# A change to a kernel

A Trainium2 kernel in raw Bass. Each change is traced through the code before it is run; then its result is given, and at the end why.

## The inputs

From the reference program:

~~~python
kernel_name = 'mk_cond_resid_d2_seqx_r8_0d1b16'
~~~

The reference program's inputs, by name, type and shape:

~~~text
x: float32 [8, 128, 512]
itok_Bx16_0_63: int32 [8, 16]
itok_B_207_1644: int32 [8]
itok_B_0_7: int32 [8]
L0_cond_Wq: float32 [4096, 512]
L0_cond_Wk: float32 [1024, 512]
L0_cond_Wv: float32 [1024, 512]
L0_cond_Wo: float32 [512, 4096]
L0_cond_q_norm_w: float32 [128]
L0_cond_k_norm_w: float32 [128]
L0_cond_k_cache: float32 [64, 32, 8, 128]
L0_cond_v_cache: float32 [64, 32, 8, 128]
L1_cond_W: float32 [512, 512]
L1_cond_Wr: float32 [8, 512]
L1_cond_A: float32 [8, 16, 512]
L1_cond_B: float32 [8, 512, 16]
~~~

## The kernel

This version passes the check below. Parts that the changes do not touch are left out, as marked.

~~~python
from contextlib import ExitStack
import numpy as np
import concourse.bass as bass
from concourse import mybir
F32 = mybir.dt.float32
F32R = mybir.dt.float32r
BF16 = mybir.dt.bfloat16
I32 = mybir.dt.int32
U32 = mybir.dt.uint32
ALU = mybir.AluOpType
ACT = mybir.ActivationFunctionType
AX_X = mybir.AxisListType.X
P = 128
B = 8
S = 128
HID = 512
D = 128
HALF = D // 2
HK = 8
REP = 4
PAGES, PSIZE, NPP = 64, 32, 16
L = PSIZE * NPP
KEYS = L + S
KT = KEYS // P
CT = L // P
KH = KEYS // 2
KC = HID // P
QW = REP * D
WW = QW + 2 * D
NH = REP + 1
# ... lines 31 to 35 left out
HB = B // 2
SCALE = 1.0 / float(np.sqrt(D))
NORM_EPS = 1e-6
# ... lines 39 to 43 left out
C_IDENT = C_INVF + HALF
# ... lines 45 to 49 left out
I_LEN = I_BLOCK + B * CT
I_LANG = I_LEN + B
I_END = I_LANG + B
TWO_PI = 2.0 * np.pi
TWO_PI_A = round(TWO_PI * 2**12) / 2**12
TWO_PI_B = float(np.float32(TWO_PI - TWO_PI_A))
PI_BELOW = 3.1415925
UNITS = ["Q", "O", "T0", "T1", "Y", "T2", "QT", "KTC", "KV", "KTN", "T3", "TN"]
NU = len(UNITS)
NBANK = 4
SPLITS = KC + 2
# ... lines 61 to 72 stand in the diff
WARM = 20
TURN_X = {(B - 1, "QT"): 3, (B - 1, "KTC"): 4, (B - 1, "KTN"): 5}
SECOND = {(G - 2, "Q"): (0, 0), (G - 2, "KV"): (0, 1), (G - 1, "Q"): (1, 0), (G - 1, "KV"): (1, 1)}
def attention_lora(nc, xT, x, wqkv, wo, kv, normw, kpos, consts, ints, w1, wB, out):
    with ExitStack() as ctx:
        def sb(name, shape, dt=F32):
            return ctx.enter_context(nc.sbuf_tensor(name, shape, dt))
        def sem(name):
            return ctx.enter_context(nc.semaphore(name))
        xt_hi, xt_lo = sb("xt_hi", [P, 2, KC * S], F32R), sb("xt_lo", [P, 2, KC * S], F32R)
        w_raw = sb("w_raw", [P, RING, WP])
        w_hi, w_lo = sb("w_hi", [P, 2, KC * WW], F32R), sb("w_lo", [P, 2, KC * WW], F32R)
        wo_raw = sb("wo_raw", [P, RING, OP])
        wo_hi, wo_lo = sb("wo_hi", [P, 2, REP * HID], F32R), sb("wo_lo", [P, 2, REP * HID], F32R)
        xsplit = nc.dram_tensor("xsplit", (B, P, 2, KC * S), F32).ap()
        kv_raw = sb("kv_raw", [P, 2, CT, 2 * D])
        y = sb("y", [P, B, HID])
        mask = sb("mask", [P, B, KEYS], BF16)
        cos = sb("cos", [P, B, HALF])
        sin = sb("sin", [P, B, D])
        cst = sb("cst", [P, C_END])
        cin = sb("cin", [P, I_END], I32)
        nw = sb("nw", [P, NH, D])
        raw = sb("raw", [P, 2, WW])
        wr = sb("wr", [P, NH, D])
        u = sb("u", [P, NH, D])
        rot = sb("rot", [P, NH, D])
        m2 = sb("m2", [P, NH, D])
# ... lines 101 to 109 left out
        sumsq = sb("sumsq", [P, NH])
        meansq = sb("meansq", [P, NH])
        rstd = sb("rstd", [P, NH])
        mhalf = sb("mhalf", [P, NH])
# ... lines 114 to 132 left out
        def head_weights(h):
            return (w_hi[:, h % 2, :].rearrange("p (k n) -> p k n", k=KC),
                    w_lo[:, h % 2, :].rearrange("p (k n) -> p k n", k=KC))
        def split_cols(g):
            if 2 <= g < HB:
                return w_hi[:, 1, (g + 2) * KC * S:(g + 3) * KC * S], w_lo[:, 1, (g + 2) * KC * S:(g + 3) * KC * S]
            return xt_hi[:, g % 2, :], xt_lo[:, g % 2, :]
        def xt_tile(part, g, k):
            return split_cols(g)[part][:, k * S:(k + 1) * S]
        def final_x(b):
            if b < 2:
                return wo_hi[:, 0, (b + 1) * HID:(b + 2) * HID], wo_lo[:, 0, (b + 1) * HID:(b + 2) * HID]
            if b < 6:
                return w_hi[:, 1, b * KC * S:(b + 1) * KC * S], w_lo[:, 1, b * KC * S:(b + 1) * KC * S]
            return xt_hi[:, b % 2, :], xt_lo[:, b % 2, :]
        def w_piece(n):
            return slice(n % B * (WP if n < (HK - 1) * B else WP1), (n % B + 1) * (WP if n < (HK - 1) * B else WP1))
        def wo_piece(n):
            return slice(n % B * OP, (n % B + 1) * OP)
        def first_w(k):
            return (wr, u, rot, m2)[k][:].rearrange("p h d -> p (h d)")[:, 0:QW]
        first_kv = w_raw[:].rearrange("p r n -> p (r n)")[:, 0:KC * 2 * D].rearrange("p (k n) -> p k n", k=KC)
        first_wo = y[:, HB:B, :].rearrange("p b h -> p (b h)")
# ... lines 156 to 162 stand in the diff
        s_wraw = [sem(f"w_piece{n}_landed") for n in range(RING)]
        s_woraw = [sem(f"wo_piece{n}_landed") for n in range(RING)]
        s_xkept = [sem("split_x_even_kept"), sem("split_x_odd_kept")]
        s_xback = [sem("split_x_even_back"), sem("split_x_odd_back")]
        s_kv = [sem("kv0_landed"), sem("kv1_landed")]
        pe_q, pe_kv, pe_qt, pe_ktc, pe_ktn = sem("pe_q"), sem("pe_kv"), sem("pe_qt"), sem("pe_ktc"), sem("pe_ktn")
        pe_s, pe_t, pe_tn, pe_o, pe_y = sem("pe_s"), sem("pe_t"), sem("pe_tn"), sem("pe_o"), sem("pe_y")
        pe_xt, pe_ar, pe_half, pe_ht, pe_out = sem("pe_xt"), sem("pe_ar"), sem("pe_half"), sem("pe_ht"), sem("pe_out")
        a_xhi, a_whi, a_wohi = sem("a_xhi"), sem("a_whi"), sem("a_wohi")
        a_sincos, a_exp, a_q, a_kv, a_sq = sem("a_sincos"), sem("a_exp"), sem("a_q"), sem("a_kv"), sem("a_sq")
        a_qt, a_ktc, a_ktn, a_pt, a_norm, a_o = sem("a_qt"), sem("a_ktc"), sem("a_ktn"), sem("a_pt"), sem("a_norm"), sem("a_o")
        a_vhi, a_table, a_h, a_ge, a_ht = sem("a_vhi"), sem("a_table"), sem("a_h"), sem("a_ge"), sem("a_ht")
        d_tab, d_xlo, d_wlo, d_wolo, d_rows = sem("d_tab"), sem("d_xlo"), sem("d_wlo"), sem("d_wolo"), sem("d_rows")
        d_mask, d_bias, d_ang, d_ss, d_u, d_m2 = sem("d_mask"), sem("d_bias"), sem("d_ang"), sem("d_ss"), sem("d_u"), sem("d_m2")
        d_qt, d_ktc, d_ktn, d_max, d_pt = sem("d_qt"), sem("d_ktc"), sem("d_ktn"), sem("d_max"), sem("d_pt")
        d_recip, d_olo, d_y = sem("d_recip"), sem("d_olo"), sem("d_y")
# ... lines 179 to 184 stand in the diff
        def wait(eng, s, g, per=1, nth=None):
            count = g * per + (per if nth is None else nth)
            if g >= 0:
                eng.wait_ge(s, count)
# ... lines 189 to 199 left out
        def turned(s, unit):
            return TURN_X.get((s - (G - B), unit))
        def wait_bank(pe, s, unit):
            n = UNITS.index(unit)
            while True:
# ... lines 205 to 210 left out
                if turned(s, UNITS[n]) is not None:
                    pe.wait_ge(d_xlo, B + turned(s, UNITS[n]) + 1)
# ... lines 213 to 236 left out
        def base_half(b, half):
            return (halves_bank(b, 1)[:, 0:HID - WLH], slice(WLH, HID)) if half else (halves_bank(b, 0)[:, 0:WLH], slice(0, WLH))
        def expert_bank(b):
            return halves_bank(b, 1)[:, HID - WLH:WLH]
        def result_bank(b):
# ... lines 242 to 259 stand in the diff
                for part in range(2):
                    sp.dma_start(xsplit[c, :, part, :], split_cols(c)[part].bitcast(F32)).then_inc(s_xkept[c % 2], 16)
            def fetch_x(g):
                sp.wait_ge(pe_kv, g - 1)
                if g < B + 2:
                    sp.wait_ge(s_xkept[g % 2], 32 * (B // 2))
                sp.dma_start(xt_hi[:, g % 2, :].bitcast(F32), xsplit[g % B, :, 0, :]).then_inc(s_xback[g % 2], 16)
                sp.dma_start(xt_lo[:, g % 2, :].bitcast(F32), xsplit[g % B, :, 1, :]).then_inc(s_xback[g % 2], 16)
            def natural_x(half):
                sp.wait_ge(d_xlo, (half + 1) * HB)
                for j in range(HB):
                    sp.dma_start(y[:, half * HB + j, :], x[half * HB + j]).then_inc(s_y[j], 16)
            def w_load(n):
                sp.wait_ge(d_wlo, SPLITS + max(0, n - RING + 1))
                src = wqkv[n // B + 1] if n < (HK - 1) * B else w1
                c = w_piece(n)
                sp.dma_start(w_raw[:, n % RING, 0:c.stop - c.start], src[:, c]).then_inc(s_wraw[n % RING], 16)
            def wo_load(n):
                if n == 0:
                    sp.wait_ge(d_mask, B)
                if n >= RING:
                    sp.wait_ge(d_wolo, REP + n - RING + 1)
                src = wo[n // B + 1] if n < (HK - 1) * B else wB
                sp.dma_start(wo_raw[:, n % RING, :], src[:, wo_piece(n)]).then_inc(s_woraw[n % RING], 16)
            def first_queries(k):
                sp.dma_start(first_w(k), w0[:, k, 0:QW]).then_inc(s_w0[k], 16)
# ... lines 286 to 299 stand in the diff
            keep_x(1)
            for s in range(G):
                if s == 0:
# ... lines 303 to 314 stand in the diff
                    natural_x(1)
                if s + 1 in WO_MID:
                    wo_load(WO_MID[s + 1])
                for n in WO_AT.get(s + 1, ()):
# ... lines 319 to 321 left out
            for b in range(B):
                sp.wait_ge(d_fin, b + 1)
                sp.dma_start(out[b], y[:, b, :]).then_inc(s_out, 16)
            sp.wait_ge(s_out, 16 * B)
        @block.gpsimd
        def _(pool):
            nc.gpsimd.memset(mhalf[:], -0.5).then_inc(p_init, 1)
            nc.gpsimd.memset(top[:], 0.0).then_inc(p_init, 1)
            def gather(g):
                pool.wait_ge(d_rows, 1)
                nc.gpsimd.tensor_scalar(rows[:, g % B, :], rows[:, g % B, :], float(PAGES * PSIZE), None,
                                        ALU.add).then_inc(p_rows, 1)
            def gather_dma(g):
                wait(pool, p_rows, g)
                wait(pool, pe_ktc, g - 2)
                wait(pool, p_v, g - 2, 2)
                for t in range(CT):
                    pool.indirect_dma_start(kv_raw[:, g % 2, t, :], None, kv[:, :],
                                            bass.IndirectOffsetOnAxis(rows[:, g % B, t:t + 1], 0)
                                            ).then_inc(s_kv[g % 2], 16)
            def inverse_norms(g):
                wait(pool, d_ss, g)
                if g == 1:
# ... lines 345 to 351 stand in the diff
                wait(pool, pe_ktn, g - 1)
                nc.gpsimd.tensor_tensor(rot[:].rearrange("p h (t d) -> p (h t) d", t=2),
                                        u[:].rearrange("p h (t d) -> p (h t) d", t=2),
                                        cos[:, g % B, :].unsqueeze(1).to_broadcast([P, 2 * NH, HALF]),
                                        ALU.mult).then_inc(p_m1, 1)
            def step(s):
# ... lines 358 to 364 stand in the diff
                    times_cosine(g1)
                    wait(pool, p_m1, g1 - 1)
                    wait(pool, d_m2, g1)
                    for a, c in ((0, HALF), (HALF, 0)):
                        nc.gpsimd.tensor_tensor(rot[:, :, a:a + HALF], rot[:, :, a:a + HALF],
                                                m2[:, :, c:c + HALF], ALU.add).then_inc(p_rot, 1)
                if has(s):
                    cached, new = kv_raw[:, s % 2, :, D:2 * D], raw[:, s % 2, QW + D:WW]
                    wait(pool, a_vhi, s, 2)
                    nc.gpsimd.tensor_tensor(v_lo[:, 0:CT, :], cached, v_hi[:, 0:CT, :].bitcast(F32), ALU.subtract).then_inc(p_v, 1)
                    nc.gpsimd.tensor_tensor(v_lo[:, CT, :], new, v_hi[:, CT, :].bitcast(F32), ALU.subtract).then_inc(p_v, 1)
                    if has(s + 2):
                        gather(s + 2)
                        gather_dma(s + 2)
# ... lines 379 to 402 stand in the diff
                    wait(act, pe_q, B * (h - 1) - 1)
                elif n % B == 1:
                    wait(act, pe_kv, B * (h - 1) - 1)
                elif n == B - 3:
# ... lines 407 to 411 left out
                nc.scalar.activation(w_hi[:, h % 2, c], w_raw[:, n % RING, 0:c.stop - c.start], ACT.Copy).then_inc(a_whi, 1)
            def wo_split(n):
# ... lines 414 to 417 left out
                nc.scalar.activation(wo_hi[:, h % 2, wo_piece(n)], wo_raw[:, n % RING, :], ACT.Copy).then_inc(a_wohi, 1)
            def first_wo_split(h):
                if h == 0:
                    act.wait_ge(s_wo0, 16)
                c = slice(h * HID, (h + 1) * HID)
                nc.scalar.activation(wo_hi[:, 0, c], first_wo[:, c], ACT.Copy).then_inc(a_wohi, 1)
            def expert_products(b):
# ... lines 425 to 430 left out
                elif b < B - 2:
                    act.wait_ge(d_base, 2 * b + 1)
                nc.scalar.activation(hflat[:, b * ER:(b + 1) * ER], expert_bank(b)[:, 0:ER], ACT.Copy).then_inc(a_h, 1)
            def sines():
                act.wait_ge(d_ang, 1)
                ang = ps[:, 0, 0:B * HALF].rearrange("p (b d) -> p b d", b=B)
                nc.scalar.activation(sin[:, :, 0:HALF], ang, ACT.Sin).then_inc(a_sincos, 1)
            def cosines():
                absang = ps[:, 1, 0:B * HALF].rearrange("p (b d) -> p b d", b=B)
                nc.scalar.activation(cos[:], absang, ACT.Sin, bias=halfpi[:, 0:1], scale=-1.0).then_inc(a_sincos, 1)
            def turn_x(s, unit):
                c = turned(s, unit)
                if c is not None:
                    act.wait_ge(pe_xt, c + 1)
                    nc.scalar.activation(final_x(c)[0], bank(unit), ACT.Copy).then_inc(a_xhi, 1)
            def final_turn(c):
# ... lines 447 to 451 left out
                nc.scalar.activation(final_x(c)[0], final_turn_bank(c), ACT.Copy).then_inc(a_xhi, 1)
            def queries(g):
                wait(act, pe_q, g)
                wait(act, d_u, g - 2)
                nc.scalar.activation(raw[:, g % 2, 0:QW], query_bank(g), ACT.Copy).then_inc(a_q, 1)
            def keys_values(g):
                wait(act, pe_kv, g)
                wait(act, p_v, g - 2, 2)
                nc.scalar.activation(raw[:, g % 2, QW:WW], keys_values_bank(g)[:, 0:2 * D], ACT.Copy).then_inc(a_kv, 1)
            def squares(g):
                wait(act, a_kv, g)
                wait(act, a_q, g)
                wait(act, d_m2, g - 1)
# ... lines 465 to 467 left out
                elif g == 1:
                    act.wait_ge(d_cos, 1)
                nc.scalar.activation((wr if g == 0 else u)[:].rearrange("p h d -> p (h d)"), raw[:, g % 2, 0:QW + D],
                                     ACT.Square).then_inc(a_sq, 1)
            def turned_queries(g):
                wait(act, pe_qt, g)
                nc.scalar.activation(qt_hi[:], bank("QT"), ACT.Copy).then_inc(a_qt, 1)
            def cached_keys(g):
                wait(act, pe_ktc, g)
                nc.scalar.activation(kt_hi[:, 0:L], bank("KTC"), ACT.Copy).then_inc(a_ktc, 1)
            def new_keys(g):
                wait(act, pe_ktn, g)
                nc.scalar.activation(kt_hi[:, L:KEYS], bank("KTN")[:, 0:S], ACT.Copy).then_inc(a_ktn, 1)
            def step(s):
                g1, g2 = s + 1, s + 2
# ... lines 483 to 486 left out
                def norm(h):
                    wait(act, d_recip, s, 4, h + 1)
                    nc.scalar.activation(ps[:, h, :], ps[:, h, :], ACT.Copy, scale=recip[:, s % 2, h:h + 1]).then_inc(a_norm, 1)
                def probs(h):
                    wait(act, pe_t, s, 4, h + 1)
                    nc.scalar.activation(pt_hi[:, 0:CT, h, :], bank(f"T{h}").rearrange("p (t q) -> p t q", t=CT),
                                         ACT.Copy).then_inc(a_pt, 1)
                if has(g1):
                    if s > 0:
# ... lines 496 to 503 stand in the diff
                    exps(1)
                    norm(1)
                if s == G:
                    expert_products(2)
                if has(g2):
                    queries(g2)
                if has(s) and s >= G - HB + 1:
                    final_turn(s - (G - HB + 1))
                if has(s):
                    if HB <= s + 3 < B:
                        split_x(s + 3)
                    exps(2)
                    norm(2)
                if has(s - 1):
                    wait(act, pe_o, s - 1)
                    wait(act, pe_y, s - 2)
                    nc.scalar.activation(o_hi[:], bank("O"), ACT.Copy).then_inc(a_o, 1)
                if has(s):
                    probs(0)
                    wait_kv(act, s)
                    wait(act, a_kv, s)
# ... lines 525 to 530 stand in the diff
                        w_split(W_MID[s])
                    if s in WO_MID:
# ... lines 533 to 542 stand in the diff
                for n in W_AT.get(s, ()):
                    w_split(n)
                if has(g1):
                    new_keys(g1)
                for n in WO_AT.get(s, ()):
                    wo_split(n)
                for unit in ("QT", "KTC", "KV", "KTN"):
                    turn_x(s, unit)
                if has(s):
# ... lines 552 to 557 stand in the diff
            nc.scalar.activation(unused[:], mhalf[:, 0:1], ACT.Sin).then_inc(a_table, 1)
            wh = head_weights(0)[0]
            def first_kv_high(c):
                act.wait_ge(s_w0kv[c], 16)
                k = slice(c * KC // 2, (c + 1) * KC // 2)
# ... lines 563 to 591 stand in the diff
                act.wait_ge(d_gd, c + 1)
                nc.scalar.activation(ge[:, c * HB:(c + 1) * HB], gd[:, c * HB:(c + 1) * HB], ACT.Exp).then_inc(a_ge, 1)
            def gated(c):
                act.wait_ge(pe_ht, c + 1)
                nc.scalar.activation(pt_hi[:, c, :, :].rearrange("p h q -> p (h q)"), ps_w[:, c, :], ACT.Copy).then_inc(a_ht, 1)
# ... lines 597 to 608 left out
        def _(dve):
            def low(out_ap, full, hi):
                return nc.vector.tensor_tensor(out_ap, full, hi.bitcast(F32), ALU.subtract)
            def w_split(n):
                dve.wait_ge(a_whi, SPLITS + n + 1)
                h, c = n // B + 1, w_piece(n)
                low(w_lo[:, h % 2, c], w_raw[:, n % RING, 0:c.stop - c.start], w_hi[:, h % 2, c]).then_inc(d_wlo, 1)
            def wo_split(n):
                dve.wait_ge(a_wohi, REP + n + 1)
                h, c = n // B + 1, wo_piece(n)
                low(wo_lo[:, h % 2, c], wo_raw[:, n % RING, :], wo_hi[:, h % 2, c]).then_inc(d_wolo, 1)
            def first_wo_split(h):
                dve.wait_ge(a_wohi, h + 1)
                c = slice(h * HID, (h + 1) * HID)
# ... lines 623 to 629 stand in the diff
                                            ALU.mult).then_inc(d_mask, 1)
            def biases():
                for b in range(B):
                    nc.vector.tensor_scalar(lang_bias[:, b, :], cst[:, C_EXPERT:C_ROW], langf[:, b:b + 1], LANG_BIAS,
                                            ALU.is_equal, ALU.mult).then_inc(d_bias, 1)
            def biased(b):
                dve.wait_ge(pe_ar, b + 1)
                nc.vector.tensor_tensor(logits[:, b, :], expert_bank(b)[:, ER:ER + E], lang_bias[:, b, :],
                                        ALU.add).then_inc(d_lg, 1)
            def add_half(b, half):
                if half == 0 and b < 2:
                    dve.wait_ge(pe_half, b + 1)
                product, cols = base_half(b, half)
                nc.vector.tensor_tensor(y[:, b, cols], product, y[:, b, cols], ALU.add).then_inc(d_base, 1)
# ... lines 644 to 646 left out
            def final_turn(c):
                dve.wait_ge(a_xhi, B + c + 1)
                low(final_x(c)[1], final_turn_bank(c), final_x(c)[0]).then_inc(d_xlo, 1)
            def turn_x(s, unit):
                c = turned(s, unit)
                if c is not None:
                    dve.wait_ge(a_xhi, B + c + 1)
                    low(final_x(c)[1], bank(unit), final_x(c)[0]).then_inc(d_xlo, 1)
            def sums_of_squares(g):
                wait(dve, a_sq, g)
                wait(dve, p_rstd, g - 1)
                nc.vector.tensor_reduce(sumsq[:], (wr if g == 0 else u)[:], AX_X, ALU.add).then_inc(d_ss, 1)
# ... lines 659 to 664 stand in the diff
                                        ALU.mult).then_inc(d_m2, 1)
            def turned_queries(g):
                wait(dve, a_qt, g)
                low(qt_lo[:], bank("QT"), qt_hi[:]).then_inc(d_qt, 1)
            def cached_keys(g):
                wait(dve, a_ktc, g)
                low(kt_lo[:, 0:L], bank("KTC"), kt_hi[:, 0:L]).then_inc(d_ktc, 1)
            def new_keys(g):
                wait(dve, a_ktn, g)
                low(kt_lo[:, L:KEYS], bank("KTN")[:, 0:S], kt_hi[:, L:KEYS]).then_inc(d_ktn, 1)
            def step(s):
                g1, b = s + 1, s % B
                def halves(keys):
                    return keys.rearrange("p (c k) -> p c k", c=2)
                def rowmax(h):
# ... lines 680 to 683 left out
                    nc.vector.tensor_tensor_reduce(out=halves(ps[:, h, :]), in0=ps_s[:, h % 2, :, 0:KH], in1=halves(mask[:, b, :]),
                                                   scale=-SCALE, scalar=3.0e38, op0=ALU.add, op1=ALU.min,
                                                   accum_out=negmax[:, s % 2, h:h + 1]).then_inc(d_max, 1)
                def over_sum(h):
                    wait(dve, a_exp, s, 4, h + 1)
                    wait(dve, a_norm, s - 2, 4)
                    nc.vector.reciprocal(recip[:, s % 2, h:h + 1], rowsum[:, s % 2, h:h + 1]).then_inc(d_recip, 1)
                def probs(h):
# ... lines 692 to 703 stand in the diff
                    add_half(s - (G - 2), 0)
# ... lines 705 to 712 stand in the diff
                    wo_split(n)
# ... lines 714 to 720 stand in the diff
                    wait(dve, p_wr, g1 - 1)
# ... lines 722 to 728 stand in the diff
                if has(s - 1):
                    wait(dve, a_o, s - 1)
                    low(o_lo[:], bank("O"), o_hi[:]).then_inc(d_olo, 1)
                if s == G:
                    biased(3)
                    add_base(3)
                    dve.wait_ge(p_init, 2)
# ... lines 736 to 742 left out
                if has(s):
                    rowmax(3)
                    probs(0)
# ... lines 746 to 751 stand in the diff
                    wait(dve, pe_y, s - 1)
                    yb = y[:, (s - 1) % B, :]
                    nc.vector.tensor_tensor(yb, bank("Y"), yb, ALU.add).then_inc(d_y, 1)
# ... lines 755 to 779 stand in the diff
                    biased(s - (G - 2))
                    add_half(s - (G - 2), 1)
                for unit in ("QT", "KTC", "KTN"):
                    turn_x(s, unit)
                if has(s):
                    probs(3)
                    wait(dve, a_pt, s, 5)
                    low(pt_lo[:, CT, :, :].rearrange("p h q -> p (h q)"), bank("TN"),
                        pt_hi[:, CT, :, :].rearrange("p h q -> p (h q)")).then_inc(d_pt, 1)
# ... lines 789 to 791 left out
            def tab(ins):
                ins.then_inc(d_gate, 1)
                n_tab[0] += 1
                dve.wait_ge(d_gate, n_tab[0])
            ang = ps[:, 0, 0:B * HALF].rearrange("p (b d) -> p b d", b=B)
            absang = ps[:, 1, 0:B * HALF].rearrange("p (b d) -> p b d", b=B)
            turns = ps[:, 2, 0:B * HALF].rearrange("p (b d) -> p b d", b=B)
            whole = ps[:, 3, 0:B * HALF].bitcast(I32).rearrange("p (b d) -> p b d", b=B)
            wh, wl = head_weights(0)
            def first_w_low(k):
                dve.wait_ge(a_whi, 2 + k + 1)
                low(wl[:, k, 0:QW], first_w(k), wh[:, k, 0:QW]).then_inc(d_wlo, 1)
            def first_kv_low(c):
                dve.wait_ge(a_whi, c + 1)
                k = slice(c * KC // 2, (c + 1) * KC // 2)
                low(wl[:, k, QW:WW], first_kv[:, k, :], wh[:, k, QW:WW]).then_inc(d_wlo, 1)
# ... lines 808 to 811 left out
            def gates(c):
                half = slice(c * HB, (c + 1) * HB)
                batches = range(c * HB, (c + 1) * HB)
                def first_index(n, values):
# ... lines 816 to 820 left out
                    tab(nc.vector.tensor_tensor(gate[:, n, half, :], cst[:, C_EXPERT:C_ROW].unsqueeze(1).to_broadcast([P, HB, E]),
                                                topf[:, n, half].unsqueeze(2).to_broadcast([P, HB, E]), ALU.is_equal))
                dve.wait_ge(d_gate, n_tab[0])
                nc.vector.tensor_tensor(gd[:, half].unsqueeze(2), top[:, half, 1:2], top[:, half, 0:1], ALU.subtract).then_inc(d_gd, 1)
                first_index(0, logits)
                tab(nc.vector.scalar_tensor_tensor(out=others[:, half, :], in0=gate[:, 0, half, :], scalar=MASKED, in1=logits[:, half, :],
                                                   op0=ALU.mult, op1=ALU.add))
                first_index(1, others)
                dve.wait_ge(a_ge, c + 1)
                tab(nc.vector.tensor_scalar(gs[:, half], ge[:, half], 1.0, None, ALU.add))
                tab(nc.vector.reciprocal(gd[:, half], gs[:, half]))
                tab(nc.vector.tensor_scalar(gw[:, 0, half], gd[:, half], LORA_SCALING, None, ALU.mult))
                tab(nc.vector.tensor_tensor(gw[:, 1, half], gw[:, 0, half], ge[:, half], ALU.mult))
                for n in range(2):
                    tab(nc.vector.tensor_tensor(gate[:, n, half, :], gate[:, n, half, :],
                                                gw[:, n, half].unsqueeze(2).to_broadcast([P, HB, E]), ALU.mult))
                tab(nc.vector.tensor_tensor(gate[:, 0, half, :], gate[:, 0, half, :], gate[:, 1, half, :], ALU.add))
                dve.wait_ge(a_h, (c + 1) * HB)
                hh = hflat[:, c * HB * ER:(c + 1) * HB * ER].rearrange("p (e r) -> p e r", r=R)
                nc.vector.tensor_tensor(hh, hh, gate[:, 0, half, :].rearrange("p b e -> p (b e)").unsqueeze(2).to_broadcast([P, HB * E, R]),
                                        ALU.mult).then_inc(d_hg, 1)
            def less_turns(part):
                tab(nc.vector.scalar_tensor_tensor(out=ang, in0=turns, scalar=-part, in1=ang, op0=ALU.mult, op1=ALU.add))
            tab(nc.vector.memset(halfpi[:], float(np.pi / 2)))
            dve.wait_ge(s_ints, 16)
            tab(nc.vector.tensor_copy(blkf[:].rearrange("p b t -> p (b t)"), cin[:, I_BLOCK:I_LEN]))
            tab(nc.vector.tensor_copy(lenf[:], cin[:, I_LEN:I_LANG]))
            tab(nc.vector.tensor_copy(langf[:], cin[:, I_LANG:I_END]))
            dve.wait_ge(s_cst, 16)
            tab(nc.vector.tensor_scalar(blkf[:], blkf[:], float(PSIZE), cst[:, C_SLOT:C_SLOT + 1], ALU.mult, ALU.add))
            nc.vector.tensor_scalar(rows[:], blkf[:], -float(PAGES * PSIZE), None, ALU.add).then_inc(d_rows, 1)
# ... lines 852 to 898 stand in the diff
                dve.wait_ge(a_ht, c + 1)
                low(pt_lo[:, c, :, :].rearrange("p h q -> p (h q)"), ps_w[:, c, :],
                    pt_hi[:, c, :, :].rearrange("p h q -> p (h q)")).then_inc(d_ht, 1)
            def add_experts(b):
                dve.wait_ge(pe_out, b + 1)
                nc.vector.tensor_tensor(y[:, b, :], result_bank(b), y[:, b, :], ALU.add).then_inc(d_fin, 1)
# ... lines 905 to 919 left out
        def _(pe):
            def turn_x(s, unit):
# ... lines 922 to 926 left out
                for k in range(KC):
# ... lines 928 to 941 left out
            def half_layer(s, unit):
# ... lines 943 to 946 left out
                pe.wait_ge(d_xlo, B + b + 1)
# ... lines 948 to 950 left out
            def free_second_layer(b):
                pe.wait_ge(d_xlo, B + b + 1)
# ... lines 953 to 968 left out
            def project_queries(g):
                if g < B:
                    pe.wait_ge(d_xlo, g + 1)
# ... lines 972 to 981 left out
                three_passes(query_bank(g), [(xt_tile(0, g, k), xt_tile(1, g, k), wh[:, k, 0:QW], wl[:, k, 0:QW])
                                         for k in range(KC)], before=weights_split).then_inc(pe_q, 1)
            def turn_new_keys(g):
# ... lines 985 to 988 left out
                nc.tensor.transpose(bank("KTN")[:, 0:S], rot[:, REP, :], ident).then_inc(pe_ktn, 1)
            def project_keys_values(g, new_keys_of=None):
# ... lines 991 to 1000 left out
                three_passes(keys_values_bank(g)[:, 0:2 * D], [(xt_tile(0, g, k), xt_tile(1, g, k), wh[:, k, QW:WW], wl[:, k, QW:WW])
                                                      for k in range(KC)], before=between).then_inc(pe_kv, 1)
            def turn_queries(g):
                if g == 0:
                    pe.wait_ge(a_scaled, 2)
                    pe.wait_ge(d_scaled, NH - 2)
# ... lines 1007 to 1019 left out
            def step(s):
                g1, g2 = s + 1, s + 2
# ... lines 1022 to 1066 left out
                if has(s) and s >= G - HB + 1:
                    pe.wait_ge(d_xlo, B + s - (G - HB + 1) + 1)
# ... lines 1069 to 1073 left out
                if has(s - 1):
# ... lines 1075 to 1077 left out
                    def output_weights_split(h):
                        if s == 1:
                            pe.wait_ge(d_wolo, h + 1)
                        elif (s - 1) % B == 0 and h == 0:
                            pe.wait_ge(d_wolo, REP + s - 1)
                    three_passes(bank("Y"), [(o_hi[:, h * S:(h + 1) * S], o_lo[:, h * S:(h + 1) * S],
                                              wo_hi[:, side, h * HID:(h + 1) * HID], wo_lo[:, side, h * HID:(h + 1) * HID])
                                             for h in range(REP)], before=output_weights_split).then_inc(pe_y, 1)
# ... lines 1086 to 1107 left out
            pe.wait_ge(d_xlo, 1)
# ... lines 1109 to 1123 left out
            def lora(b):
# ... lines 1125 to 1127 left out
                if b == 0:
                    pe.wait_ge(d_wolo, REP + (HK - 1) * B + 2)
# ... lines 1130 to 1150 left out
def kernel(**inputs):
# ... lines 1152 to 1158 left out
    xT = x.transpose(2, 0, 1).reshape(KC, P, 2, B * S // 2).transpose(2, 1, 0, 3).reshape(2, P, -1)
# ... lines 1160 to 1190 left out
~~~

## The check

Each version is built for the chip and then run in the instruction-level simulator with its race detector on. The run must end, and the outputs must be finite and agree with the reference within bounds. A version can fail by a data race, a semaphore race, a deadlock, NaN or inf, wrong values, a read of memory that it has not written, or a refusal by the build. The simulator fills memory that was never written with NaN and refuses most reads of bytes that still belong to an earlier tile. The race detector takes semaphore waits and drains, with what follows from them, as order. Queue order serves between TensorE's matmuls and transposes, except in the row-tile case below; on another engine it does not order a compute instruction's write after an earlier compute instruction's read, whatever the distance. It also counts as data races, when nothing orders them, two engines on one PSUM bank and 32-partition quadrant, reads included; two matmuls from different row tiles of one tiling mode into one bank and quadrant; and two Pool instructions in which different Q7 cores both read or both write the same 16 partitions, the cores being counted from each operand's start partition. A wait on an engine's compute instruction covers its earlier compute instructions. Most reads of SBUF or PSUM bytes last written under another tensor's name are refused, padding included.

## Change 1, to the kernel above

~~~diff
--- before.py
+++ after.py
@@ -61,12 +61,13 @@
 WP = KC * WW // B
 WP1 = KC * WL // B
 OP = REP * HID // B
+MASK_AT = {0: [1], 1: [2], 2: [3, 4], 3: [5, 6], 4: [7]}
 W_AT = {2: [2], 3: [4], 4: [6]}
 W_MID = {1: 0, 2: 1, 3: 3, 4: 5, 5: 7}
 for n in range(B, HK * B):
     W_AT[n - 3] = [n]
-WO_AT = {3: [0], 4: [1], 5: [2], 6: [4], 7: [6], 8: [7]}
-WO_MID = {6: 3, 7: 5}
+WO_AT = {5: [0], 6: [2], 7: [4], 8: [6, 7]}
+WO_MID = {6: 1, 7: 3, 8: 5}
 for n in range(B, (HK - 1) * B + 2):
     WO_AT[n + 1] = [n]
 RING = 3
@@ -156,7 +157,7 @@
         ps_s = ctx.enter_context(nc.psum_tensor("ps_s", [P, 2, 2, 512], F32))
         ps_w = ctx.enter_context(nc.psum_tensor("ps_w", [P, NBANK, 512], F32))
         s_ints, s_cst, s_nw, s_kpos = sem("ints_landed"), sem("consts_landed"), sem("norms_landed"), sem("key_numbers_landed")
-        s_xt = [sem(f"x_transposed{n}_landed") for n in range(3)]
+        s_xt = [sem(f"x_transposed{n}_of_a_half_landed") for n in range(HB)]
         s_y, s_out = [sem(f"x{n}_of_a_half_landed") for n in range(HB)], sem("out_stored")
         s_w0 = [sem(f"first_wqkv{k}_landed") for k in range(KC)]
         s_w0kv, s_wo0 = [sem("first_kv_weights0_landed"), sem("first_kv_weights1_landed")], sem("first_wo_landed")
@@ -179,6 +180,7 @@
         d_base, d_gate, d_lg, d_gd, d_hg, d_ht, d_fin = sem("d_base"), sem("d_gate"), sem("d_lg"), sem("d_gd"), sem("d_hg"), sem("d_ht"), sem("d_fin")
         p_init, p_ms, p_rstd, p_wr, p_m1, p_rot = sem("p_init"), sem("p_ms"), sem("p_rstd"), sem("p_wr"), sem("p_m1"), sem("p_rot")
         d_cos, d_rot, d_scaled, a_scaled = sem("d_cos"), sem("d_rot"), sem("d_scaled"), sem("a_scaled")
+        d_ms, d_rstd = sem("d_ms"), sem("d_rstd")
         p_v, p_rows = sem("p_v"), sem("p_rows")
         def has(g):
             return 0 <= g < G
@@ -242,18 +244,20 @@
             return (ps_w[:, 2, :], ps_w[:, 3, :], ps_w[:, 0, :], ps_s[:, 0, 1, :],
                     ps_w[:, 2, :], ps_w[:, 3, :], ps_s[:, 0, 0, :], ps_s[:, 1, 0, :])[b]
         kpos_stage = wo_raw[:].rearrange("p r n -> p (r n)")[:, 0:KEYS]
-        def xt_stage(half, c0, c1):
-            return y[:, half * HB:(half + 1) * HB, :].rearrange("p b h -> p (b h)").rearrange(
-                "p (k n) -> p k n", k=KC)[:, :, c0 * S:c1 * S]
+        def xt_stage(c):
+            return by_chunk(y[:, c, :])
         def by_chunk(cols):
             return cols.rearrange("p (k s) -> p k s", k=KC)
         hflat = w_raw[:].rearrange("p r n -> p (r n)")[:, 0:B * ER]
         block = ctx.enter_context(nc.Block())
         @block.sync
         def _(sp):
-            def x_transposed(n, half, c0, c1):
-                sp.dma_start(xt_stage(half, c0, c1), xT[half].rearrange("p (k n) -> p k n", k=KC)[:, :, c0 * S:c1 * S]
-                             ).then_inc(s_xt[n], 16)
+            def x_transposed(c):
+                if c >= HB:
+                    sp.wait_ge(d_wolo, c - HB + 1)
+                cols = slice(c % HB * S, (c % HB + 1) * S)
+                sp.dma_start(xt_stage(c), xT[c // HB].rearrange("p (k n) -> p k n", k=KC)[:, :, cols]
+                             ).then_inc(s_xt[c % HB], 16)
             def keep_x(c):
                 sp.wait_ge(a_xhi, c + 1)
                 sp.wait_ge(d_xlo, c + 1)
@@ -286,14 +290,15 @@
             w0 = wqkv[0].rearrange("p (k n) -> p k n", k=KC)
             sp.dma_start(cin[:], ints[:, :]).then_inc(s_ints, 16)
             sp.dma_start(cst[:], consts[:, :]).then_inc(s_cst, 16)
-            x_transposed(0, 0, 0, 2)
+            x_transposed(0)
             for c in range(2):
                 k = slice(c * KC // 2, (c + 1) * KC // 2)
                 sp.dma_start(first_kv[:, k, :], w0[:, k, QW:WW]).then_inc(s_w0kv[c], 16)
             for k in range(KC):
                 first_queries(k)
             sp.dma_start(nw[:].rearrange("p h d -> p (h d)"), normw[:, :]).then_inc(s_nw, 16)
-            x_transposed(1, 0, 2, 4)
+            for c in range(1, HB):
+                x_transposed(c)
             sp.dma_start(kpos_stage, kpos[:, :]).then_inc(s_kpos, 16)
             sp.dma_start(first_wo, wo[0]).then_inc(s_wo0, 16)
             keep_x(0)
@@ -303,12 +308,15 @@
                     keep_x(2)
                     keep_x(3)
                     natural_x(0)
-                    sp.wait_ge(d_wolo, REP)
-                    x_transposed(2, 1, 0, 4)
                 if s + 1 in W_MID:
                     w_load(W_MID[s + 1])
                 for n in W_AT.get(s + 1, ()):
                     w_load(n)
+                if s == 0:
+                    x_transposed(HB)
+                elif s == 1:
+                    for c in range(HB + 1, B):
+                        x_transposed(c)
                 if HB <= s + 3 < B:
                     keep_x(s + 3)
                 if s == HB:
@@ -345,7 +353,7 @@
                     pool.wait_ge(a_scaled, 2)
                     pool.wait_ge(d_scaled, NH - 2)
                 nc.gpsimd.tensor_scalar(meansq[:], sumsq[:], 1.0 / D, NORM_EPS, ALU.mult, ALU.add).then_inc(p_ms, 1)
-                wait(pool, p_ms, g)
+                wait(pool, p_ms, g - 1)
                 nc.gpsimd.tensor_tensor(rstd[:], meansq[:], mhalf[:], ALU.pow).then_inc(p_rstd, 1)
             def times_cosine(g):
                 wait(pool, d_u, g)
@@ -358,7 +366,7 @@
                 g1 = s + 1
                 if has(g1):
                     inverse_norms(g1)
-                    wait(pool, p_rstd, g1)
+                    wait(pool, p_rstd, g1 - 1)
                     wait(pool, d_u, g1 - 1)
                     nc.gpsimd.tensor_tensor(wr[:], nw[:], rstd[:].unsqueeze(2).to_broadcast([P, NH, D]),
                                             ALU.mult).then_inc(p_wr, 1)
@@ -379,24 +387,22 @@
             pool.wait_ge(d_rows, 1)
             for g in range(2):
                 gather(g)
-            pool.wait_ge(s_w0[1], 16)
+            pool.wait_ge(s_w0[0], 16)
             gather_dma(0)
+            pool.wait_ge(s_xt[1], 16)
+            gather_dma(1)
             pool.wait_ge(p_init, 2)
-            inverse_norms(0)
-            gather_dma(1)
             pool.wait_ge(s_nw, 16)
             for s in range(G + 1):
                 step(s)
         @block.scalar
         def _(act):
             def split_x(c):
-                half = c // HB
-                if c == 0 or c == 2 or c == HB:
-                    act.wait_ge(s_xt[c // 2], 16)
+                act.wait_ge(s_xt[c % HB], 16 * (c // HB + 1))
                 if c >= HB:
                     wait(act, pe_kv, c - 2)
                     act.wait_ge(s_xkept[c % 2], 32 * (c // 2))
-                nc.scalar.activation(by_chunk(split_cols(c)[0]), xt_stage(half, c % HB, c % HB + 1), ACT.Copy).then_inc(a_xhi, 1)
+                nc.scalar.activation(by_chunk(split_cols(c)[0]), xt_stage(c), ACT.Copy).then_inc(a_xhi, 1)
             def w_split(n):
                 h = n // B + 1
                 if n % B == 0:
@@ -496,8 +502,9 @@
                         keys_values(g1)
                     squares(g1)
                 if s == 0:
-                    for h in range(REP // 2):
-                        first_wo_split(h)
+                    split_x(3)
+                elif s == 1:
+                    first_wo_split(2)
                 if has(s):
                     exps(0)
                     norm(0)
@@ -525,6 +532,8 @@
                     wait(act, pe_o, s - 1)
                     nc.scalar.activation(v_hi[:, 0:CT, :], kv_raw[:, s % 2, :, D:2 * D], ACT.Copy).then_inc(a_vhi, 1)
                     nc.scalar.activation(v_hi[:, CT, :], raw[:, s % 2, QW + D:WW], ACT.Copy).then_inc(a_vhi, 1)
+                if s == 1:
+                    first_wo_split(3)
                 if has(s):
                     probs(1)
                     if s in W_MID:
@@ -533,10 +542,10 @@
                         wo_split(WO_MID[s])
                     exps(3)
                     norm(3)
+                if s == 0:
+                    first_wo_split(0)
+                if has(s):
                     probs(2)
-                if s == 0:
-                    for h in range(REP // 2, REP):
-                        first_wo_split(h)
                 if has(g1):
                     turned_queries(g1)
                     cached_keys(g1)
@@ -552,6 +561,8 @@
                     probs(3)
                     wait(act, pe_tn, s)
                     nc.scalar.activation(pt_hi[:, CT, :, :].rearrange("p h q -> p (h q)"), bank("TN"), ACT.Copy).then_inc(a_pt, 1)
+                if s == 0:
+                    first_wo_split(1)
                 if G - 2 <= s < G:
                     expert_products(s - (G - 2))
             act.wait_ge(p_init, 2)
@@ -563,29 +574,28 @@
                 nc.scalar.activation(wh[:, k, QW:WW], first_kv[:, k, :], ACT.Copy).then_inc(a_whi, 1)
             split_x(0)
             first_kv_high(0)
-            split_x(1)
             first_kv_high(1)
             for k in range(KC):
                 act.wait_ge(s_w0[k], 16)
                 nc.scalar.activation(wh[:, k, 0:QW], first_w(k), ACT.Copy).then_inc(a_whi, 1)
             keys_values(0)
-            split_x(2)
-            split_x(3)
             sines()
             queries(0)
             squares(0)
+            split_x(1)
             cosines()
             act.wait_ge(a_table, 1)
             nc.scalar.activation(unused[:], mhalf[:, 0:1], ACT.Exp).then_inc(a_table, 1)
+            cached_keys(0)
             queries(1)
-            cached_keys(0)
             act.wait_ge(d_rot, 2)
-            act.wait_ge(p_rstd, 1)
+            act.wait_ge(d_rstd, 1)
             for h in range(2):
                 nc.scalar.activation(rot[:, h, :], rot[:, h, :], ACT.Copy, scale=rstd[:, h:h + 1]).then_inc(a_scaled, 1)
-            keys_values(1)
+            split_x(2)
             turned_queries(0)
             new_keys(0)
+            keys_values(1)
             for s in range(G + 1):
                 step(s)
             def second_expert(c):
@@ -623,7 +633,7 @@
                 low(wo_lo[:, 0, c], first_wo[:, c], wo_hi[:, 0, c]).then_inc(d_wolo, 1)
             def split_x(c):
                 dve.wait_ge(a_xhi, c + 1)
-                low(by_chunk(split_cols(c)[1]), xt_stage(c // HB, c % HB, c % HB + 1), by_chunk(split_cols(c)[0])).then_inc(d_xlo, 1)
+                low(by_chunk(split_cols(c)[1]), xt_stage(c), by_chunk(split_cols(c)[0])).then_inc(d_xlo, 1)
             def masks(b0, b1):
                 for b in range(b0, b1):
                     nc.vector.tensor_scalar(mask[:, b, :], kpos_stage, lenf[:, b:b + 1], MASKED, ALU.is_ge,
@@ -659,6 +669,7 @@
             def times_sine(g):
                 wait(dve, d_u, g)
                 if g == 1:
+                    dve.wait_ge(d_tab, 1)
                     dve.wait_ge(d_rot, 2)
                 wait(dve, p_rot, g - 2, 2)
                 nc.vector.tensor_tensor(m2[:], u[:], sin[:, g % B, :].unsqueeze(1).to_broadcast([P, NH, D]),
@@ -692,12 +703,18 @@
                     wait(dve, a_pt, s, 5, h + 1)
                     low(pt_lo[:, 0:CT, h, :], bank(f"T{h}").rearrange("p (t q) -> p t q", t=CT),
                         pt_hi[:, 0:CT, h, :]).then_inc(d_pt, 1)
+                if s == 0:
+                    sums_of_squares(1)
                 if has(s):
                     rowmax(0)
                     rowmax(1)
                     over_sum(0)
-                if has(g1):
+                if s == 0:
+                    nc.vector.tensor_scalar(sin[:, :, HALF:D], sin[:, :, 0:HALF], -1.0, None, ALU.mult).then_inc(d_tab, 1)
+                elif has(g1):
                     sums_of_squares(g1)
+                if s == 1:
+                    first_wo_split(1)
                 if has(s):
                     over_sum(1)
                 if G - 2 <= s < G:
@@ -705,8 +722,8 @@
                 if s == G:
                     biased(2)
                     add_base(2)
-                if s in (1, 2):
-                    masks(3 * s - 1, 3 * s + 1)
+                if s == 1:
+                    first_wo_split(2)
                 for n in W_AT.get(s - 1, ()):
                     w_split(n)
                 for n in WO_AT.get(s - 1, ()):
@@ -714,7 +731,7 @@
                 if has(s):
                     rowmax(2)
                 if s == 0:
-                    split_x(3)
+                    over_sum(2)
                 if has(s) and s >= G - HB + 1:
                     final_turn(s - (G - HB + 1))
                 if has(g1):
@@ -722,7 +739,9 @@
                     wait(dve, d_ss, g1)
                     nc.vector.tensor_tensor(u[:].rearrange("p h d -> p (h d)"), raw[:, g1 % 2, 0:QW + D],
                                             wr[:].rearrange("p h d -> p (h d)"), ALU.mult).then_inc(d_u, 1)
-                if has(s):
+                if s == 1:
+                    first_wo_split(3)
+                if has(s) and s > 0:
                     over_sum(2)
                 if has(g1):
                     times_sine(g1)
@@ -746,6 +765,8 @@
                 if has(s):
                     probs(1)
                     over_sum(3)
+                for c in MASK_AT.get(s, ()):
+                    masks(c, c + 1)
                 if 0 < s <= B:
                     dve.wait_ge(s_y[(s - 1) % HB], 16 * ((s - 1) // HB + 1))
                 if has(s - 1):
@@ -755,25 +776,20 @@
                 if HB <= s + 3 < B:
                     split_x(s + 3)
                 if s == 0:
-                    first_wo_split(0)
-                    first_wo_split(1)
+                    split_x(3)
                 if has(s):
                     probs(2)
-                if s == 0:
-                    first_wo_split(2)
                 if has(g1):
                     turned_queries(g1)
                     cached_keys(g1)
                 if s == 0:
-                    first_wo_split(3)
+                    first_wo_split(0)
                 if s in W_MID:
                     w_split(W_MID[s])
                 if s in WO_MID:
                     wo_split(WO_MID[s])
                 if has(g1):
                     new_keys(g1)
-                if s in (1, 2):
-                    masks(3 * s + 1, 3 * s + 2)
                 if s == G - 2:
                     dve.wait_ge(d_bias, B)
                 if G - 2 <= s < G:
@@ -852,47 +868,52 @@
             tab(nc.vector.tensor_scalar(pos[:], lenf[:], cst[:, C_ROW:C_ROW + 1], None, ALU.add))
             tab(nc.vector.tensor_tensor(ang, cst[:, C_INVF:C_INVF + HALF].unsqueeze(1).to_broadcast([P, B, HALF]),
                                         pos[:].unsqueeze(2).to_broadcast([P, B, HALF]), ALU.mult))
+            tab(nc.vector.tensor_scalar(whole, ang, float(1.0 / TWO_PI), None, ALU.mult))
+            tab(nc.vector.tensor_copy(turns, whole))
             split_x(0)
-            tab(nc.vector.tensor_scalar(whole, ang, float(1.0 / TWO_PI), None, ALU.mult))
+            less_turns(TWO_PI_A)
             first_kv_low(0)
-            tab(nc.vector.tensor_copy(turns, whole))
+            less_turns(TWO_PI_B)
             first_kv_low(1)
-            less_turns(TWO_PI_A)
             first_w_low(0)
-            less_turns(TWO_PI_B)
-            for k in range(1, KC):
-                first_w_low(k)
             tab(nc.vector.tensor_scalar(ang, ang, PI_BELOW, -PI_BELOW, ALU.min, ALU.max))
+            first_w_low(1)
             nc.vector.scalar_tensor_tensor(out=absang, in0=ang, scalar=-1.0, in1=ang, op0=ALU.mult, op1=ALU.max).then_inc(d_ang, 1)
-            split_x(1)
-            dve.wait_ge(a_sincos, 1)
-            nc.vector.tensor_scalar(sin[:, :, HALF:D], sin[:, :, 0:HALF], -1.0, None, ALU.mult).then_inc(d_tab, 1)
+            first_w_low(2)
+            first_w_low(3)
             wait(dve, a_kv, 0)
             wait(dve, a_q, 0)
             dve.wait_ge(s_nw, 16)
             nc.vector.tensor_tensor(u[:].rearrange("p h d -> p (h d)"), raw[:, 0, 0:QW + D], nw[:].rearrange("p h d -> p (h d)"),
                                     ALU.mult).then_inc(d_u, 1)
             sums_of_squares(0)
-            dve.wait_ge(d_tab, 1)
-            times_sine(0)
+            dve.wait_ge(a_sincos, 1)
+            wait(dve, d_u, 0)
+            nc.vector.tensor_tensor(m2[:].rearrange("p h (t d) -> p (h t) d", t=2), u[:].rearrange("p h (t d) -> p (h t) d", t=2),
+                                    sin[:, 0, 0:HALF].unsqueeze(1).to_broadcast([P, 2 * NH, HALF]), ALU.mult).then_inc(d_m2, 1)
+            wait(dve, d_ss, 0)
+            nc.vector.tensor_scalar(meansq[:], sumsq[:], 1.0 / D, NORM_EPS, ALU.mult, ALU.add).then_inc(d_ms, 1)
+            split_x(1)
             dve.wait_ge(a_sincos, 2)
             nc.vector.tensor_tensor(rot[:].rearrange("p h (t d) -> p (h t) d", t=2), u[:].rearrange("p h (t d) -> p (h t) d", t=2),
                                     cos[:, 0, :].unsqueeze(1).to_broadcast([P, 2 * NH, HALF]), ALU.mult).then_inc(d_cos, 1)
+            dve.wait_ge(d_ms, 1)
+            dve.wait_ge(p_init, 2)
+            nc.gpsimd.tensor_tensor(rstd[:], meansq[:], mhalf[:], ALU.pow).then_inc(d_rstd, 1)
             dve.wait_ge(d_m2, 1)
             dve.wait_ge(d_cos, 1)
-            for a, c in ((0, HALF), (HALF, 0)):
-                nc.vector.tensor_tensor(rot[:, :, a:a + HALF], rot[:, :, a:a + HALF], m2[:, :, c:c + HALF],
-                                        ALU.add).then_inc(d_rot, 1)
+            for a, c, op in ((0, HALF, ALU.subtract), (HALF, 0, ALU.add)):
+                nc.vector.tensor_tensor(rot[:, :, a:a + HALF], rot[:, :, a:a + HALF], m2[:, :, c:c + HALF], op).then_inc(d_rot, 1)
             dve.wait_ge(d_rot, 2)
-            wait(dve, p_rstd, 0)
-            for h in range(2, NH):
+            dve.wait_ge(d_rstd, 1)
+            for h in range(NH - 1, 1, -1):
                 nc.vector.tensor_scalar(rot[:, h, :], rot[:, h, :], rstd[:, h:h + 1], None, ALU.mult).then_inc(d_scaled, 1)
             cached_keys(0)
-            split_x(2)
             turned_queries(0)
             new_keys(0)
+            split_x(2)
             dve.wait_ge(s_kpos, 16)
-            masks(0, 2)
+            masks(0, 1)
             for s in range(G + 1):
                 step(s)
             def gated(c):
~~~

### Trace

1. The diff, in order.
   - Tables: `MASK_AT` is new. `WO_AT` and `WO_MID` are rescheduled.
   - Semaphores: `s_xt` goes from three to HB = 4. `d_ms` and `d_rstd` are new.
   - `xt_stage(c)` is now `y[:, c, :]`. `x_transposed(c)` moves one chunk, and for c >= 4 waits on `d_wolo`.
   - SP: the loads of chunks 4 to 7 move into steps 0 and 1.
   - Pool: the `p_ms` and `p_rstd` waits drop by one. `inverse_norms(0)` is removed. The gather waits become `s_w0[0]` and `s_xt[1]`.
   - ACT: `split_x`, `first_wo_split`, `cached_keys` and `keys_values(1)` move. The scaling waits on `d_rstd`.
   - DVE: splits, masks, `over_sum(2)` and `sums_of_squares(1)` move. The prologue computes `m2`, `meansq` and `rstd` for g = 0, and negative sine moves to step 0.

2. `s_xt`. Chunk c uses slot c % 4. Chunk 0 waits for 16, chunk 3 for 16, chunk 4 for 32 on slot 0, chunk 7 for 32 on slot 3. Each slot receives one +16 per load. Slot 0's second load follows `natural_x(0)`, whose wait is `d_xlo` >= 4; `split_x(0)` had waited for slot 0's first 16. The counts agree.

3. Staging overwrites. `first_wo` is `y[:, HB:B, :]`, and `first_wo_split(h)` reads columns h*512, which is batch 4 + h. `x_transposed(4)` waits for `d_wolo` >= 1, chunk 5 for 2, chunk 7 for 4. Each `first_wo_split` on DVE also waits for the ACT half through `a_wohi`. Both readers are covered. On DVE the order 0 (step 0), then 1, 2, 3 (step 1) matches ACT's order: 0, 1 in step 0, then 2, 3.

4. `wo` pieces. With B = 8, WO[0] is loaded before step 5, piece 1 comes from `WO_MID[6]`, 2 from `WO_AT[6]`, 3 from `WO_MID[7]`, 4 from `WO_AT[7]`, 5 from `WO_MID[8]`, and 6 and 7 from `WO_AT[8]`. ACT takes the mid piece of a step before its AT pieces, so the order is 0 to 7. DVE does AT pieces one step later, at `WO_AT.get(s - 1)`, before that step's mid piece, which also gives 0, 1, 2 and so on. `wo_load(0)` waits for `d_mask` >= 8. `MASK_AT` gives 1 + 1 + 1 + 2 + 2 + 1 = 8 masks, finished in step 4, and SP issues that load in its step 4. Mask b is made by step b - 1 at the latest. That wait is satisfiable.

5. Pool counts. `wait` computes `count = g * per + per`. Pool now calls `inverse_norms` first with g = 1 from `step(0)`. It increments `p_ms` to 1, and `wait(pool, p_ms, 0)` asks for 1. `p_rstd` likewise becomes 1, and `wait(pool, p_rstd, g1 - 1)` asks for 1. The Pool side is consistent with the removed call: after `inverse_norms(g)`, `p_rstd` equals g, not g + 1.

6. Who else reads `p_rstd`? ACT's and DVE's prologue waits moved to `d_rstd`. `sums_of_squares(g)` is unchanged:
   `wait(dve, a_sq, g)`
   `wait(dve, p_rstd, g - 1)`
   For g = 0 the second wait is skipped, since g - 1 is negative. `d_ss` becomes 1. For g = 1, called early in DVE's `step(0)`, it becomes `wait_ge(p_rstd, 1)`.
   Does anything supply that 1? Before the change `inverse_norms(0)` did. Now the first increment is in `inverse_norms(1)`, which opens with `wait(pool, d_ss, g)`, that is `d_ss` >= 2. The second `d_ss` increment is on the `tensor_reduce` behind DVE's `p_rstd` wait. Pool needs `d_ss` = 2 from DVE, and DVE needs `p_rstd` = 1 from Pool. This is a cycle on every schedule. No other printed line increments `p_rstd`, and the new `pow` increments `d_rstd` instead.

7. The new `rstd` instruction for g = 0 stands in the DVE body, but reads `nc.gpsimd.tensor_tensor(rstd[:], meansq[:], mhalf[:], ALU.pow).then_inc(d_rstd, 1)`. Does its engine run it there?
   - It names Pool while the DVE body is being written. If it lands in the DVE body's block, which Pool does not execute, `d_rstd` stays 0.
   - If it is appended to Pool's stream, it stands behind all of Pool's steps, because the Pool body is written first. Pool's `inverse_norms(1)` waits `a_scaled` >= 2, and ACT's scaling waits `d_rstd` >= 1.
   In both readings `d_rstd` cannot reach 1, and DVE stops at its own `wait_ge(d_rstd, 1)`. Whether the builder instead refuses such a placement is not shown; the Trainium skill does not say.

8. Prologue arithmetic. `m2` is u times positive sine for both halves. The first half of `rot` subtracts `m2[:, :, HALF:]`, and the second adds `m2[:, :, 0:HALF]`. Formerly `sin[:, :, HALF:D]` was negative sine and both halves were added, so the values agree. `sin[:, :, HALF:D]` is written in `step(0)` before `times_sine(1)`, which waits `d_tab` >= 1. `u` is read by `m2` after `wait(dve, d_u, 0)`, and `sumsq` by `meansq` after `d_ss` >= 1. The operands are SBUF float32, and DVE may read them.

9. `rstd` and `meansq` reuse. Pool's `inverse_norms(1)` overwrites them after the `a_scaled` and `d_scaled` waits, which cover the g = 0 readers. The reversed loop from NH - 1 down to 2 still gives NH - 2 = 3 increments. This closes.

10. Gathers. The wait on `s_w0[0]` is pacing only. `gather_dma(1)` needs `p_rows` >= 2, supplied by `gather(1)`. Its `pe_ktc` and `p_v` waits are negative and skipped. No fault here.

11. Weighing. The `p_rstd`/`d_ss` cycle of step 6 is certain from printed lines. The misplaced Pool instruction of step 7 would stop the run even earlier, in the prologue, also as a wait that is never met; its only other ending would be a refusal by the builder. No printed line gives a race or wrong value ahead of either. The forecast is that the engines wait on each other for ever.

Verdict before the run: it deadlocks (chance of passing: 2 in 100).

### Result

The version deadlocked.

~~~text
DeadlockException: Deadlock detected!
simulate(): machine quiescent with 19 timeline(s) still parked — deadlock:
  core 0 I-10344: parked on SemWait { wait: SyncWait { sync_type: semaphore, id: 201, ant_name: Some("a_scaled"), wait_mode: sem_ge_imm, wait_value: Some(2), wait_reg: None }, receive_overhead_ns: 12 }
  core 0 I-2754: parked on SemWait { wait: SyncWait { sync_type: semaphore, id: 203, ant_name: Some("d_rstd"), wait_mode: sem_ge_imm, wait_value: Some(1), wait_reg: None }, receive_overhead_ns: 8 }
  core 0 I-587: parked on SemWait { wait: SyncWait { sync_type: semaphore, id: 174, ant_name: Some("d_ss"), wait_mode: sem_ge_imm, wait_value: Some(2), wait_reg: None }, receive_overhead_ns: 8 }
  core 0 I-6419: parked on SemWait { wait: SyncWait { sync_type: semaphore, id: 203, ant_name: Some("d_rstd"), wait_mode: sem_ge_imm, wait_value: Some(1), wait_reg: None }, receive_overhead_ns: 7 }
[cut]
~~~

## Trying a fix

Steps 6 and 7 found it: Pool awaits `d_ss` 2; ACT and DVE await `d_rstd` 1; the list is cut. Pool must run `pow` before its steps, and `sums_of_squares` must count one less. Likewise `first_wo_split(3)` on DVE blocks `over_sum(2)`, which ACT's `norm(2)` awaits first.

~~~diff
--- before.py
+++ after.py
@@ -393,4 +393,6 @@
             gather_dma(1)
             pool.wait_ge(p_init, 2)
+            pool.wait_ge(d_ms, 1)
+            nc.gpsimd.tensor_tensor(rstd[:], meansq[:], mhalf[:], ALU.pow).then_inc(d_rstd, 1)
             pool.wait_ge(s_nw, 16)
             for s in range(G + 1):
@@ -506,4 +508,5 @@
                 elif s == 1:
                     first_wo_split(2)
+                    first_wo_split(3)
                 if has(s):
                     exps(0)
@@ -533,6 +536,4 @@
                     nc.scalar.activation(v_hi[:, 0:CT, :], kv_raw[:, s % 2, :, D:2 * D], ACT.Copy).then_inc(a_vhi, 1)
                     nc.scalar.activation(v_hi[:, CT, :], raw[:, s % 2, QW + D:WW], ACT.Copy).then_inc(a_vhi, 1)
-                if s == 1:
-                    first_wo_split(3)
                 if has(s):
                     probs(1)
@@ -665,5 +666,5 @@
             def sums_of_squares(g):
                 wait(dve, a_sq, g)
-                wait(dve, p_rstd, g - 1)
+                wait(dve, p_rstd, g - 2)
                 nc.vector.tensor_reduce(sumsq[:], (wr if g == 0 else u)[:], AX_X, ALU.add).then_inc(d_ss, 1)
             def times_sine(g):
@@ -899,6 +900,4 @@
                                     cos[:, 0, :].unsqueeze(1).to_broadcast([P, 2 * NH, HALF]), ALU.mult).then_inc(d_cos, 1)
             dve.wait_ge(d_ms, 1)
-            dve.wait_ge(p_init, 2)
-            nc.gpsimd.tensor_tensor(rstd[:], meansq[:], mhalf[:], ALU.pow).then_inc(d_rstd, 1)
             dve.wait_ge(d_m2, 1)
             dve.wait_ge(d_cos, 1)
~~~

Pool now supplies `d_rstd` after `d_ms`, before `step(0)`. The new count in `sums_of_squares` skips g = 1 and asks g - 1 afterwards, which covers Pool's read of `sumsq`. ACT makes its fourth `wo` split before `norm(2)`, so DVE can reach `over_sum(2)` in step 1. The remaining risk lies in left-out waits, likely those on `d_mask` or on the reordered PSUM banks. Chance of passing: 66 in 100.

The patched version passed the check.

The run confirms that Pool can supply `d_rstd` and that the engines no longer stop, in the simulator only, since the patched version was not run on a chip. The patch cures the cycles. It gives up ACT's later place for `first_wo_split(3)`, which now precedes `exps(0)` in step 1. No run tested that hunk or the `p_rstd` hunk alone. The forecast's risk in left-out waits was a guess, and none showed.

## Why change 1 failed

The rule that decides the case is in the code: each `wait_ge` needs increments that can run before it on every engine it depends on. Before the change `inverse_norms(0)` in Pool's prologue supplied both `rstd` for g = 0 and the first `p_rstd`, which protected the prologue and `sums_of_squares(1)`. The change wrote that `pow` in DVE's body but left it an instruction of Pool, so `d_rstd` is never raised before ACT's and DVE's waits on it, which the messages name.

Two further cycles follow by the same rule, though DVE stopped ahead of its part in both. When the first trip of a producer goes and nothing else supplies its increments, waits on its count must drop by as many. And where two engines hand work to each other, the order of the steps on each must not close a ring of waits. In step 1, ACT's `norm(2)` needs `d_recip` 4 + 3 = 7, which comes from DVE's `over_sum(2)`. That stood behind DVE's wait for `a_wohi` 4, an increment that ACT made only after `norm(2)`.

The Trainium skill's page Debugging Trainium Hangs lists unsatisfiable semaphore waits as a cause of hangs, so a chip would hang too (not run).

The trace in hindsight. The forecast of the trace was right. Step 7 decided it: "In both readings `d_rstd` cannot reach 1". One detail is false: step 4 says that `MASK_AT` gives 8 masks, but it gives 7, and the eighth (mask 0) is `masks(0, 1)` in DVE's prologue. The total of 8 and the conclusion on `wo_load(0)` stand. Step 6's cycle is sound by count. Pool reached its side, the wait for `d_ss` 2 in the messages, but DVE stopped before its own, as step 11 allowed. The trace missed the cycle through `first_wo_split(3)` and `norm(2)` in step 1: step 3 compared the order of the splits on DVE and ACT with each other, but not with the `d_recip` waits between them. In the patched version the waits for `d_rstd` 1 and `a_wohi` 4 can be met, and `sums_of_squares(1)` no longer waits for `p_rstd`. The result settles step 7's open doubt about a refusal, since the build accepted the placement. It leaves open which of the two placements occurred.

To carry over. When a change moves an instruction into another engine's body or drops the first trip of a counted producer, check which stream executes it, and recount every wait on its semaphore, including unchanged ones on other engines. When it moves a handed-over piece of work, check its place on both engines against the other waits between them.
